# A change to a kernel

A Trainium2 kernel in raw Bass. Each change is traced through the code before it is run; then its result is given, and at the end why.

## The inputs

From the reference program:

~~~python
kernel_name = 'mk_xattn_seq_d4_seqx_r4_5462b0'
~~~

The reference program's inputs, by name, type and shape:

~~~text
x: float32 [64, 128, 256]
ctx_512: float32 [64, 128, 128]
fside_BxSxS_0: float32 [64, 128, 128]
L0_xattn_Wq: float32 [256, 256]
L0_xattn_bq: float32 [256]
L0_xattn_Wk: float32 [128, 256]
L0_xattn_bk: float32 [256]
L0_xattn_Wv: float32 [128, 256]
L0_xattn_bv: float32 [256]
L0_xattn_Wo: float32 [256, 256]
L0_xattn_bo: float32 [256]
L1_xattn_a_ln1_g: float32 [256]
L1_xattn_a_ln1_b: float32 [256]
L1_xattn_a_ln2_g: float32 [128]
L1_xattn_a_ln2_b: float32 [128]
L1_xattn_a_Wq: float32 [256, 256]
L1_xattn_a_bq: float32 [256]
L1_xattn_a_Wk: float32 [128, 256]
L1_xattn_a_bk: float32 [256]
L1_xattn_a_Wv: float32 [128, 256]
L1_xattn_a_bv: float32 [256]
L1_xattn_a_Wo: float32 [256, 256]
L1_xattn_a_bo: float32 [256]
L1_xattn_v_ln1_g: float32 [256]
L1_xattn_v_ln1_b: float32 [256]
L1_xattn_v_ln2_g: float32 [128]
L1_xattn_v_ln2_b: float32 [128]
L1_xattn_v_Wq: float32 [256, 256]
L1_xattn_v_bq: float32 [256]
L1_xattn_v_Wk: float32 [128, 256]
L1_xattn_v_bk: float32 [256]
L1_xattn_v_Wv: float32 [128, 256]
L1_xattn_v_bv: float32 [256]
L1_xattn_v_Wo: float32 [256, 256]
L1_xattn_v_bo: float32 [256]
L1_xattn_ln_g: float32 [256]
L1_xattn_ln_b: float32 [256]
L1_xattn_fc_W: float32 [256, 256]
L1_xattn_fc_b: float32 [256]
L2_xattn_Wq: float32 [256, 256]
L2_xattn_bq: float32 [256]
L2_xattn_Wk: float32 [128, 256]
L2_xattn_bk: float32 [256]
L2_xattn_Wv: float32 [128, 256]
L2_xattn_bv: float32 [256]
L2_xattn_gamma: float32 [256]
L2_xattn_beta: float32 [256]
L3_xattn_Wq: float32 [256, 256]
L3_xattn_bq: float32 [256]
L3_xattn_Wk: float32 [128, 256]
L3_xattn_bk: float32 [256]
L3_xattn_Wv: float32 [128, 256]
L3_xattn_bv: float32 [256]
L3_xattn_Wo: float32 [256, 256]
L3_xattn_bo: float32 [256]
~~~

## The kernel

This version passes the check below. Parts that the changes do not touch are left out, as marked.

~~~python
from contextlib import ExitStack
import concourse.bass as bass
from concourse import mybir
F32 = mybir.dt.float32
F32R = mybir.dt.float32r
ALU = mybir.AluOpType
ACT = mybir.ActivationFunctionType
AX = mybir.AxisListType
P = 128
D = 256
T = D // P
BATCH = 64
GROUP = 2
GROUPS = BATCH // GROUP
# ... lines 15 to 51 stand in the diff
LAYERS = {"L0": ["L0"], "L1": ["L1a", "L1v"], "L3": ["L3"]}
ATTENTIONS = ["L0", "L1a", "L1v", "L3"]
# ... lines 54 to 70 left out
class Queue:
    def __init__(self, marks, name):
        self.marks, self.name, self.items, self.reached = marks, name, [], {}
    def wait(self, step, group=0):
# ... lines 75 to 81 left out
    def op(self, method, *args, done=None, **kw):
        if done is None:
            self.items.append(lambda e: method(*args, **kw))
        else:
            sem = self.marks.raised(self.name, *done, 1)
            self.items.append(lambda e: method(*args, **kw).then_inc(sem, 1))
    def dma(self, method, dst, src, done):
        sem = self.marks.raised(done[0], *done, 16)
        self.items.append(lambda e: method(dst, src).then_inc(sem, 16))
# ... lines 91 to 95 left out
        self.banks, self.pe, self.marks = banks, pe, marks
        self.readers = [None] * len(banks)
    def take(self, step, group=0):
# ... lines 99 to 105 left out
def build(nc, ins, out):
    stack = ExitStack()
    with stack:
        marks = Marks(nc, stack)
        pe, act, dve, pool, sp = (Queue(marks, n) for n in ("pe", "act", "dve", "pool", "sp"))
        mm, tr = nc.tensor.matmul, nc.tensor.transpose
        def sb(name, shape, dtype=F32, where=stack):
            return where.enter_context(nc.sbuf_tensor(name, shape, dtype))
        def ring(name, copies, shape, dtype=F32):
            return [sb(f"{name}_{i}", shape, dtype) for i in range(copies)]
        banks = Banks([stack.enter_context(nc.psum_tensor(f"bank{i}", [P, 512], F32)) for i in range(BANKS)], pe, marks)
        ident = sb("ident", [P, P])
# ... lines 118 to 148 stand in the diff
            if k != "L2":
                xT_lo[k] = ring(f"xT_lo_{k}", [P, T, TOK], F32R)
            if k != "fc":
                prob[k] = ring(f"prob_{k}", [P, A[k] * GROUP, P])
# ... lines 153 to 158 stand in the diff
            layer_buffers(k)
        stats, mean_var, var_eps, rstd, shift = ({} for _ in range(5))
        for k, n in {"keys": A["L1"] * GROUP, "ln1": GROUP, "lnf": GROUP, "ln2": GROUP}.items():
            stats[k] = ring(f"stats_{k}", [P, n, 6])
# ... lines 163 to 169 stand in the diff
            total[k] = ring(f"total_{k}", [P, A[k] * GROUP])
            inv_total[k] = ring(f"inv_total_{k}", [P, A[k] * GROUP])
        stage, temp = {}, {}
        with ExitStack() as staging:
            for a in ATTENTIONS + ["L2"]:
                stage[a] = {"WqT": sb(f"WqT_{a}", [P, T, D], where=staging), "WkT": sb(f"WkT_{a}", [P, T, P], where=staging)}
# ... lines 176 to 192 stand in the diff
        layer_buffers("L3")
        x_res = ring("x_res", [P, GROUP, D])
        y = ring("y", [P, GROUP, D])
        def at(buffers, g):
            return buffers[g % len(buffers)]
# ... lines 198 to 202 left out
        def col(name, t=0, of=cols):
            n = COLS.index(name)
            return of[:, n, t:t + 1]
        def row(name, width=D):
# ... lines 207 to 223 left out
        def constants():
            pool.op(nc.gpsimd.memset, ident[:], 0.0, done=("zeroed", 0))
            pool.wait("zeroed")
            pool.op(nc.gpsimd.affine_select, out=ident[:], in_=ident[:], compare_op=ALU.not_equal, fill=1.0,
                    base=0, pattern=[[-1, P]], channel_multiplier=1, done=("ident", 0))
# ... lines 229 to 236 stand in the diff
            dve.wait("vectors")
            dve.op(v.tensor_scalar, scaled_cols[:].rearrange("p n t -> p (n t)"), cols[:].rearrange("p n t -> p (n t)"),
# ... lines 239 to 244 left out
        def replicate(a, name, what, n):
# ... lines 246 to 260 stand in the diff
            dve.wait(*produced)
            for i, scale in enumerate(scales):
# ... lines 263 to 307 left out
        def prep_m(a):
# ... lines 309 to 314 left out
            for n, (stationary, moving) in enumerate(terms):
                pe.op(mm, bank[:, 0:1], stationary, moving, start=n == 0, stop=n == len(terms) - 1, done=("prod_m", a))
# ... lines 317 to 324 stand in the diff
                terms += [(temp[a]["bv"][:, h, :], stage[a]["Wo"][:, h, :]) for h in range(T)]
                if a in LN_KEYS:
                    pe.wait("rep_b2", a)
                    pe.wait("N0", a)
                    terms += [(temp[a]["b2"][:], temp[a]["N0"][:])]
# ... lines 330 to 353 stand in the diff
            bank = banks.take("M2T")
# ... lines 355 to 357 left out
            act.wait("prod_M", "L2")
            act.op(nc.scalar.activation, M2T[:], bank[:, 0:D], ACT.Copy, scale=SCALE, done=("M2T", 0))
            bank = banks.take("k_bias2")
            for e in range(T):
                for h in range(T):
                    pe.op(mm, bank[:, e:e + 1], w["WqT"][:, h, e * P:(e + 1) * P], col("L2_bk", h, scaled_cols),
# ... lines 364 to 372 stand in the diff
            act.wait("spread")
            act.op(nc.scalar.activation, gamma_row[:], bank[:, 0:D], ACT.Copy, done=("gamma_row", 0))
# ... lines 375 to 386 left out
        held = {}
        def step(name):
            def keep(function):
# ... lines 390 to 396 stand in the diff
                    dve.op(v.tensor_copy, dst, src, done=done)
                elif name in ON_VECTOR:
                    dve.op(v.tensor_scalar, dst, src, bias, None, ALU.add, done=done)
                elif bias is None:
# ... lines 401 to 408 stand in the diff
            return f"{what}{g % len(ring)}"
        def split_evacuation(produced, hi_step, lo_step, hi, lo, freed_by):
            @step(hi_step)
            def _(g):
                engine = engine_of(hi_step)
                engine.wait(produced, g)
                engine.wait(freed_by, g - len(hi))
                evacuate(hi_step, g, [(flat(at(hi, g)), flat_like(held[produced, g], hi), None)])
            @step(lo_step)
            def _(g):
                dve.wait(hi_step, g)
                dve.wait(freed_by, g - len(lo))
                dve.op(v.tensor_tensor, flat(at(lo, g)), flat_like(held.pop((produced, g)), hi),
                       flat(at(hi, g)).bitcast(F32), ALU.subtract, done=(lo_step, g))
        def flat(tile):
            return tile[:] if len(tile.shape) == 2 else tile[:].rearrange("p a n -> p (a n)")
# ... lines 425 to 429 left out
        def transposed(k, src, after, freed_by):
            @step(f"T_{k}")
            def _(g):
                pe.wait(after(g), g)
# ... lines 434 to 442 left out
            else:
                @step(f"hi_{k}")
                def _(g):
                    engine = engine_of(f"hi_{k}")
                    engine.wait(f"T_{k}", g)
                    engine.wait(freed_by, g - len(xT_hi[k]))
                    evacuate(f"hi_{k}", g, [(flat(at(xT_hi[k], g)), held.pop((f"T_{k}", g))[:], None)])
        def blocks_transposed(produce, evacuated, n, src, after, dst, freed_by):
            @step(produce)
            def _(g):
                pe.wait(after(g), g)
                bank = held[produce, g] = banks.take(evacuated, g)
                for b, block in enumerate(blocks(bank, n)):
                    pe.op(tr, block, at(src, g)[:, b, :], ident[:], done=(produce, g) if b == n - 1 else None)
            @step(evacuated)
            def _(g):
                engine = engine_of(evacuated)
                engine.wait(produce, g)
                engine.wait(freed_by, g - len(dst))
                evacuate(evacuated, g, [(at(dst, g)[:], held.pop((produce, g))[:, 0:n * P], None)])
        def queries_and_scores(k, kT, after):
# ... lines 464 to 477 left out
            def _(g):
                engine = engine_of(f"q_{k}")
                engine.wait(f"Q_{k}", g)
                engine.wait("m", LAYERS[k][-1])
                engine.wait(f"S_{k}", g - len(qT[k]))
                bank = held.pop((f"Q_{k}", g))
                evacuate(f"q_{k}", g, [(at(qT[k], g)[:, i * TOK:(i + 1) * TOK], bank[:, i * TOK:(i + 1) * TOK],
# ... lines 485 to 497 stand in the diff
                dve.wait(f"S_{k}", g)
                dve.wait(f"exp_{k}", g - len(neg_max[k]))
                dve.op(v.tensor_reduce, at(neg_max[k], g)[:], held[f"S_{k}", g][:, 0:n * P].rearrange("p (b k) -> p b k", k=P),
                       AX.X, ALU.max, negate=True, done=(f"max_{k}", g))
            @step(f"exp_{k}")
            def _(g):
                act.wait(f"max_{k}", g)
                act.wait(freed_by, g - len(prob[k]))
                act.wait(f"inv_{k}", g - len(total[k]))
                for b, block in enumerate(blocks(held.pop((f"S_{k}", g)), n)):
                    act.op(nc.scalar.activation, at(prob[k], g)[:, b, :], block, ACT.Exp,
                           bias=at(neg_max[k], g)[:, b:b + 1], accum_out=at(total[k], g)[:, b:b + 1],
                           done=(f"exp_{k}", g) if b == n - 1 else None)
# ... lines 511 to 527 stand in the diff
                bank = held[f"O_{k}", g] = banks.take(f"oT_lo_{k}", g)
                n = A[k] * GROUP
                for b, (block, p) in enumerate(zip(blocks(bank, n), blocks(at(probT[k], g), n))):
# ... lines 531 to 571 stand in the diff
                st, mv = at(stats[k], g), at(mean_var[k], g)
                for w in after(g):
                    dve.wait(w, g)
                dve.wait(f"mv_{k}", g - len(stats[k]))
# ... lines 576 to 582 stand in the diff
                dve.wait(f"rstd_{k}", g - len(var_eps[k]))
                dve.op(v.tensor_scalar, at(var_eps[k], g)[:], mv[:, :, 1], eps, None, ALU.add, done=(f"ve_{k}", g))
            @step(f"rstd_{k}")
# ... lines 586 to 594 stand in the diff
                dve.wait(f"norm_{k}", g - len(shift[k]))
                dve.op(v.scalar_tensor_tensor, out=at(shift[k], g)[:], in0=at(mean_var[k], g)[:, :, 0], scalar=-1.0,
# ... lines 597 to 646 stand in the diff
            engine = engine_of("b2")
            engine.wait("B2", g)
            engine.wait("k_bias2")
# ... lines 650 to 674 stand in the diff
            products = []
            for b in range(GROUP):
                for t in range(T):
                    s = slice(b * P, (b + 1) * P)
# ... lines 679 to 685 stand in the diff
            pe.wait("hi_L2", g)
            pe.wait("b2", g)
            bank = held["S_L2", g] = banks.take("exp_L2", g)
            for b in range(GROUP):
                s = slice(b * P, (b + 1) * P)
# ... lines 691 to 720 stand in the diff
            sp.dma(nc.sync.dma_start, seqs(out, g), at(y, g)[:], done=(loaded("stored", y, g), g))
        order = [(STARTS[name] + g * PERIOD, g, name) for name in steps for g in range(GROUPS)]
        order += [(PREPARATIONS[name], -1, name) for name in preparations]
        for _, g, name in sorted(order):
# ... lines 725 to 728 left out
        for g in range(GROUPS - len(y), GROUPS):
            sp.wait(loaded("stored", y, g), g)
        block = stack.enter_context(nc.Block())
# ... lines 732 to 736 left out
def layout(inputs):
    import numpy as np
# ... lines 739 to 745 stand in the diff
        if a != "L2":
# ... lines 747 to 770 left out
    arrays = layout({n: np.asarray(a) for n, a in inputs.items()})
    ins = {n: nc.dram_tensor(f"in_{n}", a.shape, mybir.dt.from_np(a.dtype), kind="ExternalInput").ap()
           for n, a in arrays.items()}
# ... lines 774 to 777 left out
~~~

## The check

Each version is built for the chip and then run in the instruction-level simulator with its race detector on. The run must end, and the outputs must be finite and agree with the reference within bounds. A version can fail by a data race, a semaphore race, a deadlock, NaN or inf, wrong values, a read of memory that it has not written, or a refusal by the build. The simulator fills memory that was never written with NaN and refuses most reads of bytes that still belong to an earlier tile.

## Change 1, to the kernel above

~~~diff
--- before.py
+++ after.py
@@ -15,37 +15,37 @@
 TOK = GROUP * P
 BANKS = 8
 PERIOD = 184
-STARTS = {"load_x": -100, "load_ctx": -100, "load_side": -100, "T_L0": 26, "stats_keys": 30, "hi_L0": 33,
-          "rstd_keys": 47, "lo_L0": 51, "shift_keys": 59, "norm_keys": 62, "Q_L0": 85, "q_L0": 93, "T_ctx": 121,
-          "T_keys": 123, "t_ctx": 128, "S_L0": 133, "B2": 137, "t_keys": 145, "b2": 149, "max_L0": 153,
-          "exp_L0": 159, "V2": 165, "inv_L0": 170, "v2": 178, "prob_L0": 201, "PT_L0": 212, "pT_L0": 230,
-          "O_L0": 236, "oT_hi_L0": 245, "oT_lo_L0": 253, "OUT_L0": 292, "out_L0": 320, "stats_ln1": 328,
-          "rstd_ln1": 367, "shift_ln1": 379, "norm_ln1": 383, "T_L1": 396, "hi_L1": 415, "lo_L1": 422, "Q_L1": 431,
-          "q_L1": 446, "S_L1": 465, "max_L1": 493, "exp_L1": 501, "inv_L1": 517, "prob_L1": 544, "PT_L1": 560,
-          "pT_L1": 566, "O_L1": 595, "oT_hi_L1": 617, "oT_lo_L1": 624, "OUT_L1": 635, "out_L1": 653,
-          "stats_lnf": 661, "rstd_lnf": 675, "shift_lnf": 689, "norm_lnf": 692, "T_fc": 710, "hi_fc": 717,
-          "lo_fc": 734, "OUT_fc": 743, "out_fc": 760, "T_L2": 771, "hi_L2": 779, "S_L2": 786, "max_L2": 801,
-          "exp_L2": 807, "inv_L2": 816, "prob_L2": 821, "OUT_L2": 833, "out_L2": 847, "stats_ln2": 856,
-          "rstd_ln2": 870, "shift_ln2": 885, "norm_ln2": 890, "T_L3": 904, "x_res": 908, "hi_L3": 915,
-          "lo_L3": 923, "Q_L3": 943, "q_L3": 952, "S_L3": 958, "max_L3": 967, "exp_L3": 972, "inv_L3": 982,
-          "prob_L3": 998, "PT_L3": 1012, "pT_L3": 1017, "O_L3": 1027, "oT_hi_L3": 1037, "oT_lo_L3": 1042,
-          "OUT_L3": 1049, "out_L3": 1069, "store": 1078}
+STARTS = {"load_x": -100, "load_ctx": -100, "load_side": -100, "stats_keys": 26, "B2": 26, "x_bias": 42,
+          "hi_L0": 43, "b2": 68, "lo_L0": 79, "rstd_keys": 91, "shift_keys": 114, "norm_keys": 117, "Q_L0": 132,
+          "T_keys": 138, "q_L0": 140, "t_keys": 145, "S_L0": 155, "max_L0": 191, "exp_L0": 196, "PT_L0": 206,
+          "pT_L0": 211, "inv_L0": 212, "O_L0": 223, "oT_hi_L0": 235, "oT_lo_L0": 240, "OUT_L0": 270, "out_L0": 280,
+          "stats_ln1": 290, "rstd_ln1": 307, "shift_ln1": 319, "norm_ln1": 322, "T_L1": 334, "hi_L1": 343,
+          "lo_L1": 353, "Q_L1": 361, "q_L1": 376, "S_L1": 400, "max_L1": 429, "exp_L1": 439, "inv_L1": 458,
+          "prob_L1": 461, "PT_L1": 475, "pT_L1": 484, "O_L1": 491, "oT_hi_L1": 504, "oT_lo_L1": 514, "OUT_L1": 523,
+          "out_L1": 541, "x2_bias": 549, "T_fc": 549, "hi_fc": 557, "stats_lnf": 566, "lo_fc": 576,
+          "rstd_lnf": 579, "OUT_fc": 587, "out_fc": 608, "T_L2": 621, "hi_L2": 635, "S_L2": 642, "max_L2": 653,
+          "exp_L2": 661, "inv_L2": 670, "prob_L2": 692, "O_L2": 701, "sums_L2": 708, "oT_hi_L2": 710,
+          "x3_bias": 710, "oT_lo_L2": 722, "OUT_L2": 729, "out_L2": 746, "stats_ln2": 758, "rstd_ln2": 770,
+          "shift_ln2": 785, "norm_ln2": 792, "T_L3": 805, "x_res": 813, "hi_L3": 815, "lo_L3": 825, "Q_L3": 833,
+          "q_L3": 853, "S_L3": 859, "max_L3": 865, "exp_L3": 875, "inv_L3": 884, "PT_L3": 887, "pT_L3": 891,
+          "O_L3": 902, "oT_hi_L3": 909, "oT_lo_L3": 915, "OUT_L3": 926, "out_L3": 935, "store": 945}
 PREPARATIONS = {"load_first": -110, "constants": -109, "load_rest": 2, "keys_L0": 5, "products_L0": 6,
                 "vectors_L0": 7, "L2": 10, "keys_L1": 30, "products_L1": 50, "vectors_L1": 90, "keys_L3": 110,
                 "fc": 120, "products_L3": 140, "vectors_L3": 160}
-COPIES = {"x_in": 3, "ctx_in": 7, "side_in": 2, "ctxT": 5, "keys": 4, "keysT": 3, "V2": 4, "B2": 4, "x1": 3,
-          "x2": 1, "xhat_ln1": 1, "xhat_lnf": 1, "xhat_ln2": 1, "x3": 1, "x4": 1, "x_res": 2, "y": 2,
-          "xT_hi_L0": 1, "xT_lo_L0": 1, "prob_L0": 1, "neg_max_L0": 1, "total_L0": 1, "inv_total_L0": 1,
-          "qT_L0": 1, "probT_L0": 1, "oT_hi_L0": 1, "oT_lo_L0": 1, "xT_hi_L1": 1, "xT_lo_L1": 1, "prob_L1": 1,
-          "neg_max_L1": 1, "total_L1": 1, "inv_total_L1": 1, "qT_L1": 1, "probT_L1": 1, "oT_hi_L1": 1,
-          "oT_lo_L1": 1, "xT_hi_fc": 1, "xT_lo_fc": 1, "xT_hi_L2": 1, "prob_L2": 1, "neg_max_L2": 1, "total_L2": 1,
-          "inv_total_L2": 1, "xT_hi_L3": 1, "xT_lo_L3": 1, "prob_L3": 1, "neg_max_L3": 1, "total_L3": 1,
-          "inv_total_L3": 1, "qT_L3": 1, "probT_L3": 1, "oT_hi_L3": 1, "oT_lo_L3": 1, "stats_keys": 1,
-          "mean_var_keys": 1, "var_eps_keys": 1, "rstd_keys": 1, "shift_keys": 1, "stats_ln1": 1,
-          "mean_var_ln1": 1, "var_eps_ln1": 1, "rstd_ln1": 1, "shift_ln1": 1, "stats_lnf": 1, "mean_var_lnf": 1,
-          "var_eps_lnf": 1, "rstd_lnf": 1, "shift_lnf": 1, "stats_ln2": 1, "mean_var_ln2": 1, "var_eps_ln2": 1,
-          "rstd_ln2": 1, "shift_ln2": 1}
+COPIES = {"x_in": 2, "x_bias": 2, "x2_bias": 1, "token_sums": 1, "x3_bias": 1, "ctx_in": 6, "side_in": 2,
+          "keys": 3, "keysT": 2, "B2": 4, "x1": 2, "x2": 1, "xhat_ln1": 1, "xhat_ln2": 1, "x3": 1, "x4": 1,
+          "x_res": 1, "y": 2, "xT_hi_L0": 1, "xT_lo_L0": 1, "prob_L0": 1, "neg_max_L0": 1, "total_L0": 1,
+          "inv_total_L0": 1, "qT_L0": 1, "probT_L0": 1, "oT_hi_L0": 1, "oT_lo_L0": 1, "xT_hi_L1": 1, "xT_lo_L1": 1,
+          "prob_L1": 1, "neg_max_L1": 1, "total_L1": 1, "inv_total_L1": 1, "qT_L1": 1, "probT_L1": 1,
+          "oT_hi_L1": 1, "oT_lo_L1": 1, "xT_hi_fc": 1, "xT_lo_fc": 1, "xT_hi_L2": 1, "prob_L2": 1, "neg_max_L2": 1,
+          "total_L2": 1, "inv_total_L2": 1, "oT_hi_L2": 1, "oT_lo_L2": 1, "xT_hi_L3": 1, "xT_lo_L3": 1,
+          "prob_L3": 1, "neg_max_L3": 1, "total_L3": 1, "inv_total_L3": 1, "qT_L3": 1, "probT_L3": 1,
+          "oT_hi_L3": 1, "oT_lo_L3": 1, "stats_keys": 1, "mean_var_keys": 1, "var_eps_keys": 1, "rstd_keys": 1,
+          "shift_keys": 1, "stats_ln1": 1, "mean_var_ln1": 1, "var_eps_ln1": 1, "rstd_ln1": 1, "shift_ln1": 1,
+          "stats_lnf": 1, "mean_var_lnf": 1, "var_eps_lnf": 1, "rstd_lnf": 1, "stats_ln2": 1, "mean_var_ln2": 1,
+          "var_eps_ln2": 1, "rstd_ln2": 1, "shift_ln2": 1}
 ON_VECTOR = ()
+ON_SCALAR = ('prob_L1',)
 SCALE = float(D) ** -0.5
 EPS_L1 = 1e-5
 EPS_L2 = 1e-6
@@ -118,31 +118,35 @@
         minus_half = sb("minus_half", [P, 2 * GROUP])
         ones_r = sb("ones_r", [P, P], F32R)
         ones_row = sb("ones_row", [1, P])
+        ones_col = sb("ones_col", [P, 1])
+        mean_of_D = sb("mean_of_D", [P, P])
         cols = sb("cols", [P, len(COLS), T])
         scaled_cols = sb("scaled_cols", [P, len(COLS), T])
         gamma_row = sb("gamma_row", [P, D])
+        bias = {k: sb(f"bias_{k}", [P, D]) for k in ("L0", "fc", "L2v", "L3")}
         M_hi = {a: sb(f"M_hi_{a}", [P, T, P], F32R) for a in ATTENTIONS}
         M_lo = {a: sb(f"M_lo_{a}", [P, T, P], F32R) for a in ATTENTIONS}
         N_hi = {a: sb(f"N_hi_{a}", [P, D], F32R) for a in ATTENTIONS}
         N_lo = {a: sb(f"N_lo_{a}", [P, D], F32R) for a in ATTENTIONS}
         m_col = {a: sb(f"m_{a}", [P, 1]) for a in ATTENTIONS}
         F_hi, F_lo = sb("F_hi", [P, T, D], F32R), sb("F_lo", [P, T, D], F32R)
-        M2T, Wv2, k_bias2 = sb("M2T", [P, D]), sb("Wv2", [P, D]), sb("k_bias2", [P, T])
-        bias_hl = {k: sb(f"bias_{k}", [P, D], F32R) for k in ("L0", "L1", "fc", "L2v", "L3")}
+        M2T, k_bias2 = sb("M2T", [P, D]), sb("k_bias2", [P, T])
+        Wv2_hi, Wv2_lo = sb("Wv2_hi", [P, D], F32R), sb("Wv2_lo", [P, D], F32R)
+        bias_hl = sb("bias_hl", [P, D], F32R)
         def ring(name, shape, dtype=F32):
             return [sb(f"{name}_{i}", shape, dtype) for i in range(COPIES[name])]
         A = {k: len(LAYERS.get(k, [k])) for k in ("L0", "L1", "L2", "L3")}
-        x_in = ring("x_in", [P, GROUP, D])
-        ctx_in = ring("ctx_in", [P, GROUP, P])
+        x_in = ring("x_in", [P, 2, GROUP * D])
+        ctx_in = ring("ctx_in", [P, 2 * GROUP, P])
         side_in = ring("side_in", [P, GROUP, P])
-        ctxT = ring("ctxT", [P, TOK])
         keys = ring("keys", [P, A["L1"] * GROUP, P])
         keysT = ring("keysT", [P, A["L1"] * TOK])
-        V2 = ring("V2", [P, GROUP, D])
         B2 = ring("B2", [P, T, TOK])
         x1 = ring("x1", [P, GROUP, D])
         x2 = ring("x2", [P, GROUP, D])
-        xhat = {"ln1": ring("xhat_ln1", [P, GROUP, D]), "lnf": ring("xhat_lnf", [P, GROUP, D])}
+        x_bias = ring("x_bias", [P, GROUP, D])
+        x2_bias = ring("x2_bias", [P, GROUP, D])
+        xhat = {"ln1": ring("xhat_ln1", [P, GROUP, D])}
         xT_hi, xT_lo, qT, prob, probT, oT_hi, oT_lo = ({} for _ in range(7))
         def layer_buffers(k):
             xT_hi[k] = ring(f"xT_hi_{k}", [P, T, TOK], F32 if k == "L2" else F32R)
@@ -153,6 +157,7 @@
             if k in LAYERS:
                 qT[k] = ring(f"qT_{k}", [P, A[k] * TOK])
                 probT[k] = ring(f"probT_{k}", [P, A[k] * TOK])
+            if k != "fc":
                 oT_hi[k] = ring(f"oT_hi_{k}", [P, A[k] * TOK], F32R)
                 oT_lo[k] = ring(f"oT_lo_{k}", [P, A[k] * TOK], F32R)
         for k in ("L0", "L1", "fc"):
@@ -163,7 +168,8 @@
             mean_var[k] = ring(f"mean_var_{k}", [P, n, 2])
             var_eps[k] = ring(f"var_eps_{k}", [P, n])
             rstd[k] = ring(f"rstd_{k}", [P, n])
-            shift[k] = ring(f"shift_{k}", [P, n])
+            if k != "lnf":
+                shift[k] = ring(f"shift_{k}", [P, n])
         neg_max, total, inv_total = {}, {}, {}
         for k in A:
             neg_max[k] = ring(f"neg_max_{k}", [P, A[k] * GROUP])
@@ -176,17 +182,20 @@
                 if a != "L2":
                     stage[a]["WvT"] = sb(f"WvT_{a}", [P, T, P], where=staging)
                     stage[a]["Wo"] = sb(f"Wo_{a}", [P, T, D], where=staging)
-            fcW = sb("fcW", [P, T, D], where=staging)
+            fcW, fc_gained, fc_centred = (sb(n, [P, T, D], where=staging) for n in ("fcW", "fc_gained", "fc_centred"))
+            Wv2 = sb("Wv2", [P, D], where=staging)
+            bias_hi = sb("bias_hi", [P, D], F32R, where=staging)
             rows = sb("rows", [1, len(ROWS), D], where=staging)
             for a in ATTENTIONS + ["fc"]:
-                temp[a] = {"bv": sb(f"rep_bv_{a}", [P, T, P], where=staging), "hi": sb(f"bias_hi_{a}", [P, D], F32R, where=staging)}
+                temp[a] = {"bv": sb(f"rep_bv_{a}", [P, T, P], where=staging)}
             for a in ("L1a", "L1v"):
                 temp[a]["N0"] = sb(f"N0_{a}", [P, D], where=staging)
                 temp[a]["b2"] = sb(f"rep_b2_{a}", [P, P], where=staging)
             for a in ("L1a", "L1v", "L3"):
                 temp[a]["M0"] = sb(f"M0_{a}", [P, T, P], where=staging)
-            temp["L2v"] = {"hi": sb("bias_hi_L2v", [P, D], F32R, where=staging)}
         x3 = ring("x3", [P, GROUP, D])
+        token_sums = ring("token_sums", [P, GROUP])
+        x3_bias = ring("x3_bias", [P, GROUP, D])
         x4 = ring("x4", [P, GROUP, D])
         xhat["ln2"] = ring("xhat_ln2", [P, GROUP, D])
         layer_buffers("L2")
@@ -229,8 +238,9 @@
             pool.op(nc.gpsimd.memset, minus_half[:], -0.5)
             pool.op(nc.gpsimd.memset, ones_r[:].bitcast(F32), 1.0)
             pool.op(nc.gpsimd.memset, ones_row[:], 1.0)
-            for k in bias_hl:
-                pool.op(nc.gpsimd.memset, bias_hl[k][:].bitcast(F32), 0.0, done=("constants", 0))
+            pool.op(nc.gpsimd.memset, ones_col[:], 1.0)
+            pool.op(nc.gpsimd.memset, mean_of_D[:], 1.0 / D)
+            pool.op(nc.gpsimd.memset, bias_hl[:].bitcast(F32), 0.0, done=("constants", 0))
             pe.wait("constants")
             dve.wait("constants")
             act.wait("constants")
@@ -246,15 +256,17 @@
             for t in range(n):
                 pool.op(nc.gpsimd.tensor_copy, temp[a][what][:, t, :] if n > 1 else temp[a][what][:],
                         col(name, t).to_broadcast([P, P]), done=(f"rep_{what}", a))
-        def bias_row(key, a, bank, produced):
+        def bias_row(key, bank, produced):
             act.wait(*produced)
+            if key != "L1":
+                act.op(nc.scalar.activation, bias[key][:], bank[:, 0:D], ACT.Copy, done=("bias", key))
+                return
+            act.op(nc.scalar.activation, bias_hi[:], bank[:, 0:D], ACT.Copy, done=("bias_hi", key))
+            act.op(nc.scalar.activation, bias_hl[0:1, :], bank[0:1, 0:D], ACT.Copy, done=("bias_hl", key))
             dve.wait(*produced)
-            hi = temp[a]["hi"]
-            act.op(nc.scalar.activation, hi[:], bank[:, 0:D], ACT.Copy, done=("bias_hi", key))
-            act.op(nc.scalar.activation, bias_hl[key][0:1, :], bank[0:1, 0:D], ACT.Copy, done=("bias_hl", key))
             dve.wait("bias_hi", key)
-            dve.op(v.tensor_tensor, bias_hl[key][32:33, :], bank[32:33, 0:D], hi[32:33, :].bitcast(F32), ALU.subtract,
-                   done=("bias_lo", key))
+            dve.op(v.tensor_tensor, bias_hl[32:33, :], bank[32:33, 0:D], bias_hi[32:33, :].bitcast(F32), ALU.subtract,
+                   done=("bias", key))
         def split_product(hi, lo, bank, produced, name, a, scales):
             width = D // len(scales)
             act.wait(*produced)
@@ -317,8 +329,7 @@
             act.wait("prod_m", a)
             act.op(nc.scalar.activation, m_col[a][:], bank[:, 0:1], ACT.Copy, done=("m", a))
         def prep_bias(key, attentions, extra):
-            last = attentions[-1]
-            bank = banks.take("bias_lo", key)
+            bank = banks.take("bias", key)
             terms = []
             for a in attentions:
                 pe.wait("rep_bv", a)
@@ -330,24 +341,31 @@
             terms += [(ones_row[:], row(r)) for r in extra]
             for n, (stationary, moving) in enumerate(terms):
                 pe.op(mm, bank[:, 0:D], stationary, moving, start=n == 0, stop=n == len(terms) - 1, done=("prod_n", key))
-            bias_row(key, last, bank, ("prod_n", key))
+            bias_row(key, bank, ("prod_n", key))
         def prep_fc():
             replicate("fc", "fc_b", "bv", T)
+            act.wait("w_fc")
+            for t in range(T):
+                act.op(nc.scalar.activation, fc_gained[:, t, :], fcW[:, t, :], ACT.Copy, scale=col("fc_g", t), done=("fc_gained", 0))
             pe.wait("w_fc")
             pe.wait("rep_bv", "fc")
-            bank = banks.take("bias_lo", "fc")
+            bank = banks.take("bias", "fc")
             terms = [(temp["fc"]["bv"][:, t, :], fcW[:, t, :]) for t in range(T)] + [(ones_row[:], row("fc_bias"))]
             for n, (stationary, moving) in enumerate(terms):
                 pe.op(mm, bank[:, 0:D], stationary, moving, start=n == 0, stop=n == len(terms) - 1, done=("prod_n", "fc"))
-            act.wait("w_fc")
-            dve.wait("w_fc")
+            bias_row("fc", bank, ("prod_n", "fc"))
+            pe.wait("fc_gained")
+            bank = banks.take("fc_centred")
             for t in range(T):
-                act.op(nc.scalar.activation, F_hi[:, t, :], fcW[:, t, :], ACT.Copy, scale=col("fc_g", t), done=("F_hi", 0))
+                pe.op(mm, bank[:, 0:D], mean_of_D[:], fc_gained[:, t, :], start=t == 0, stop=t == T - 1, done=("fc_mean", 0))
+            dve.wait("fc_mean")
+            for t in range(T):
+                dve.op(v.tensor_tensor, fc_centred[:, t, :], fc_gained[:, t, :], bank[:, 0:D], ALU.subtract,
+                       done=("fc_centred", 0))
+            act.wait("fc_centred")
+            act.op(nc.scalar.activation, F_hi[:], fc_centred[:], ACT.Copy, done=("F_hi", 0))
             dve.wait("F_hi")
-            for t in range(T):
-                dve.op(v.scalar_tensor_tensor, out=F_lo[:, t, :], in0=fcW[:, t, :], scalar=col("fc_g", t),
-                       in1=F_hi[:, t, :].bitcast(F32), op0=ALU.mult, op1=ALU.subtract, done=("F_lo", 0))
-            bias_row("fc", "fc", bank, ("prod_n", "fc"))
+            dve.op(v.tensor_tensor, F_lo[:], fc_centred[:], F_hi[:].bitcast(F32), ALU.subtract, done=("F_lo", 0))
         def prep_L2():
             w = stage["L2"]
             pe.wait("w_L2")
@@ -364,9 +382,13 @@
                           start=h == 0, stop=h == T - 1, done=("prod_m", "L2"))
             act.wait("prod_m", "L2")
             act.op(nc.scalar.activation, k_bias2[:], bank[:, 0:T], ACT.Copy, done=("k_bias2", 0))
-            bank = banks.take("bias_lo", "L2v")
+            bank = banks.take("bias", "L2v")
             pe.op(mm, bank[:, 0:D], ones_row[:], row("L2_bv"), start=True, stop=True, done=("prod_n", "L2"))
-            bias_row("L2v", "L2v", bank, ("prod_n", "L2"))
+            bias_row("L2v", bank, ("prod_n", "L2"))
+            act.wait("w_L2")
+            act.op(nc.scalar.activation, Wv2_hi[:], Wv2[:], ACT.Copy, done=("Wv2_hi", 0))
+            dve.wait("Wv2_hi")
+            dve.op(v.tensor_tensor, Wv2_lo[:], Wv2[:], Wv2_hi[:].bitcast(F32), ALU.subtract, done=("N_lo", "L2"))
         def prep_gamma():
             bank = banks.take("gamma_row")
             pe.op(mm, bank[:, 0:D], ones_row[:], row("L3_g1"), start=True, stop=True, done=("spread", 0))
@@ -390,7 +412,7 @@
                 steps[name] = function
                 return function
             return keep
-        def evacuate(name, g, pieces, last=True):
+        def evacuate(name, g, pieces):
             for i, (dst, src, bias) in enumerate(pieces):
                 done = (name, g) if i == len(pieces) - 1 else None
                 if name in ON_VECTOR and bias is None:
@@ -401,8 +423,8 @@
                     act.op(nc.scalar.activation, dst, src, ACT.Copy, done=done)
                 else:
                     act.op(nc.scalar.activation, dst, src, ACT.Identity, bias=bias, done=done)
-        def engine_of(name):
-            return dve if name in ON_VECTOR else act
+        def engine_of(name, usual=act):
+            return dve if name in ON_VECTOR else act if name in ON_SCALAR else usual
         def blocks(bank, n):
             return [bank[:, b * P:(b + 1) * P] for b in range(n)]
         def loaded(what, ring, g):
@@ -485,13 +507,13 @@
                                         m_col[a][:, 0:1]) for i, a in enumerate(LAYERS[k])])
             @step(f"S_{k}")
             def _(g):
-                pe.wait(after, g)
+                pe.wait(after(g), g)
                 pe.wait(f"q_{k}", g)
                 bank = held[f"S_{k}", g] = banks.take(f"exp_{k}", g)
                 n = A[k] * GROUP
-                for b, (block, q, c) in enumerate(zip(blocks(bank, n), blocks(at(qT[k], g), n), blocks(at(kT, g), n))):
+                for b, (block, q, c) in enumerate(zip(blocks(bank, n), blocks(at(qT[k], g), n), blocks(kT(g), n))):
                     pe.op(mm, block, q, c, start=True, stop=True, done=(f"S_{k}", g) if b == n - 1 else None)
-        def softmax(k, freed_by):
+        def softmax(k, freed_by, divided_by):
             n = A[k] * GROUP
             @step(f"max_{k}")
             def _(g):
@@ -511,17 +533,26 @@
             @step(f"inv_{k}")
             def _(g):
                 dve.wait(f"exp_{k}", g)
-                dve.wait(f"prob_{k}", g - len(inv_total[k]))
+                dve.wait(divided_by, g - len(inv_total[k]))
                 dve.op(v.reciprocal, at(inv_total[k], g)[:], at(total[k], g)[:], done=(f"inv_{k}", g))
+            if divided_by != f"prob_{k}":
+                return
             @step(f"prob_{k}")
             def _(g):
-                pool.wait(f"inv_{k}", g)
+                engine = engine_of(f"prob_{k}", pool)
+                engine.wait(f"inv_{k}", g)
                 p = at(prob[k], g)
                 for b in range(n):
-                    pool.op(nc.gpsimd.tensor_scalar, p[:, b, :], p[:, b, :], at(inv_total[k], g)[:, b:b + 1], 1.0,
-                            ALU.mult, ALU.mult, done=(f"prob_{k}", g) if b == n - 1 else None)
-        def attended(k, natural):
-            blocks_transposed(f"PT_{k}", f"pT_{k}", A[k] * GROUP, prob[k], lambda g: f"prob_{k}", probT[k], f"O_{k}")
+                    done = (f"prob_{k}", g) if b == n - 1 else None
+                    scale = at(inv_total[k], g)[:, b:b + 1]
+                    if engine is act:
+                        act.op(nc.scalar.activation, p[:, b, :], p[:, b, :], ACT.Copy, scale=scale, done=done)
+                    elif engine is dve:
+                        dve.op(v.tensor_scalar, p[:, b, :], p[:, b, :], scale, None, ALU.mult, done=done)
+                    else:
+                        pool.op(nc.gpsimd.tensor_scalar, p[:, b, :], p[:, b, :], scale, 1.0, ALU.mult, ALU.mult, done=done)
+        def attended(k, natural, after):
+            blocks_transposed(f"PT_{k}", f"pT_{k}", A[k] * GROUP, prob[k], lambda g: after, probT[k], f"O_{k}")
             @step(f"O_{k}")
             def _(g):
                 pe.wait(f"pT_{k}", g)
@@ -531,41 +562,55 @@
                     pe.op(mm, block, at(natural, g)[:, b, :], p, start=True, stop=True,
                           done=(f"O_{k}", g) if b == n - 1 else None)
             split_evacuation(f"O_{k}", f"oT_hi_{k}", f"oT_lo_{k}", oT_hi[k], oT_lo[k], f"OUT_{k}")
-        def wide_bias(key, bank):
-            pe.wait("bias_hl", key)
-            pe.wait("bias_lo", key)
-            pe.op(mm, bank[:], ones_r[:], bias_hl[key][:].unsqueeze(1).to_broadcast([P, GROUP, D]),
-                  start=True, stop=False)
-        def project(k):
+        def project(k, weights):
             @step(f"OUT_{k}")
             def _(g):
                 bank = held[f"OUT_{k}", g] = banks.take(f"out_{k}", g)
-                for a in LAYERS[k]:
+                for a, _, _ in weights:
                     pe.wait("N_lo", a)
-                wide_bias(k, bank)
+                if k == "L1":
+                    pe.wait("bias", "L1")
+                    pe.op(mm, bank[:], ones_r[:], bias_hl[:].unsqueeze(1).to_broadcast([P, GROUP, D]), start=True, stop=False)
                 pe.wait(f"oT_lo_{k}", g)
                 hi, lo = at(oT_hi[k], g), at(oT_lo[k], g)
                 products = []
                 for b in range(GROUP):
-                    for i, a in enumerate(LAYERS[k]):
+                    for i, (_, N_h, N_l) in enumerate(weights):
                         s = slice((i * GROUP + b) * P, (i * GROUP + b + 1) * P)
-                        products += [(b, hi[:, s], N_hi[a][:]), (b, hi[:, s], N_lo[a][:]), (b, lo[:, s], N_hi[a][:])]
-                accumulate(f"OUT_{k}", g, bank, products)
-        def accumulate(name, g, bank, products):
+                        products += [(b, hi[:, s], N_h[:]), (b, hi[:, s], N_l[:]), (b, lo[:, s], N_h[:])]
+                accumulate(f"OUT_{k}", g, bank, products, opened=k == "L1")
+        def N_of(k):
+            return [(a, N_hi[a], N_lo[a]) for a in LAYERS[k]]
+        def accumulate(name, g, bank, products, opened=False):
             for n, (b, stationary, moving) in enumerate(products):
-                last = n == len(products) - 1
-                pe.op(mm, bank[:, b * D:(b + 1) * D], stationary, moving, start=False, stop=last,
-                      done=(name, g) if last else None)
-        def residual(k, add, after, dst, freed_by):
+                first = not opened and (n == 0 or products[n - 1][0] != b)
+                last = n == len(products) - 1 or (not opened and products[n + 1][0] != b)
+                pe.op(mm, bank[:, b * D:(b + 1) * D], stationary, moving, start=first,
+                      stop=last, done=(name, g) if n == len(products) - 1 else None)
+        def residual(k, add, after, dst, freed_by, scale=None):
             @step(f"out_{k}")
             def _(g):
                 dve.wait(f"OUT_{k}", g)
-                dve.wait(after(g), g)
+                dve.wait(after, g)
                 for r in freed_by(g - len(dst)):
                     dve.wait(r, g - len(dst))
-                dve.op(v.tensor_tensor, flat(at(dst, g)), held.pop((f"OUT_{k}", g))[:], flat(at(add, g)), ALU.add,
-                       done=(f"out_{k}", g))
-        def layernorm(k, sources, after, dst, eps, freed_by):
+                bank = held.pop((f"OUT_{k}", g))
+                if scale is None:
+                    dve.op(v.tensor_tensor, flat(at(dst, g)), bank[:], flat(at(add, g)), ALU.add, done=(f"out_{k}", g))
+                    return
+                for b in range(GROUP):
+                    dve.op(v.scalar_tensor_tensor, out=at(dst, g)[:, b, :], in0=bank[:, b * D:(b + 1) * D],
+                           scalar=at(scale, g)[:, b:b + 1], in1=at(add, g)[:, b, :], op0=ALU.mult, op1=ALU.add,
+                           done=(f"out_{k}", g) if b == GROUP - 1 else None)
+        def plus_row(name, key, src, view, after, dst, freed_by):
+            @step(name)
+            def _(g):
+                pool.wait("bias", key)
+                pool.wait(after(g), g)
+                pool.wait(freed_by, g - len(dst))
+                pool.op(nc.gpsimd.tensor_tensor, at(dst, g)[:], view(at(src, g)),
+                        bias[key][:].unsqueeze(1).to_broadcast([P, GROUP, D]), ALU.add, done=(name, g))
+        def moments(k, sources, after, eps, mean_read_by, rstd_read_by):
             tiles = [(ring, b) for ring in sources for b in range(GROUP)]
             @step(f"stats_{k}")
             def _(g):
@@ -576,7 +621,7 @@
                 for n, (src, b) in enumerate(tiles):
                     dve.op(v.bn_stats, st[:, n, :], at(src, g)[:, b, :], done=(f"st_{k}", g) if n == len(tiles) - 1 else None)
                 dve.wait(f"st_{k}", g)
-                dve.wait(f"shift_{k}", g - len(mean_var[k]))
+                dve.wait(mean_read_by, g - len(mean_var[k]))
                 for n in range(len(tiles)):
                     dve.op(v.bn_aggr, mv[:, n, :], st[:, n, :], done=(f"mv_{k}", g) if n == len(tiles) - 1 else None)
                 dve.wait(f"mv_{k}", g)
@@ -586,9 +631,11 @@
             def _(g):
                 pool.wait(f"ve_{k}", g)
                 pool.wait("constants")
-                pool.wait(f"shift_{k}", g - len(rstd[k]))
+                pool.wait(rstd_read_by, g - len(rstd[k]))
                 pool.op(nc.gpsimd.tensor_tensor, at(rstd[k], g)[:], at(var_eps[k], g)[:], minus_half[:, 0:len(tiles)],
                         ALU.pow, done=(f"rstd_{k}", g))
+        def layernorm(k, sources, after, dst, freed_by):
+            tiles = [(ring, b) for ring in sources for b in range(GROUP)]
             @step(f"shift_{k}")
             def _(g):
                 dve.wait(f"rstd_{k}", g)
@@ -597,50 +644,50 @@
                        in1=at(rstd[k], g)[:], op0=ALU.mult, op1=ALU.mult, done=(f"shift_{k}", g))
             @step(f"norm_{k}")
             def _(g):
-                engine, method = (dve, v.tensor_scalar) if f"norm_{k}" in ON_VECTOR else (pool, nc.gpsimd.tensor_scalar)
+                engine = engine_of(f"norm_{k}", pool)
                 for w in after(g):
                     engine.wait(w, g)
                 engine.wait(f"shift_{k}", g)
                 for r in freed_by:
                     engine.wait(r, g - len(dst))
                 for n, (src, b) in enumerate(tiles):
-                    engine.op(method, at(dst, g)[:, n, :], at(src, g)[:, b, :], at(rstd[k], g)[:, n:n + 1],
-                              at(shift[k], g)[:, n:n + 1], ALU.mult, ALU.add,
-                              done=(f"norm_{k}", g) if n == len(tiles) - 1 else None)
+                    done = (f"norm_{k}", g) if n == len(tiles) - 1 else None
+                    to, of = at(dst, g)[:, n, :], at(src, g)[:, b, :]
+                    scale, offset = at(rstd[k], g)[:, n:n + 1], at(shift[k], g)[:, n:n + 1]
+                    if engine is act:
+                        act.op(nc.scalar.activation, to, of, ACT.Identity, bias=offset, scale=scale, done=done)
+                    else:
+                        method = v.tensor_scalar if engine is dve else nc.gpsimd.tensor_scalar
+                        engine.op(method, to, of, scale, offset, ALU.mult, ALU.add, done=done)
         def seqs(tensor, g):
             return tensor[g * GROUP:(g + 1) * GROUP].rearrange("b p e -> p b e")
-        def group_load(what, source, ring, freed_by):
+        def group_load(what, ring, freed_by):
             @step(f"load_{what}")
             def _(g):
-                sp.wait(freed_by, g - len(ring))
-                sp.dma(nc.sync.dma_start, at(ring, g)[:], seqs(ins[source], g), done=(loaded(what, ring, g), g))
-        group_load("x", "x", x_in, "out_L0")
-        group_load("ctx", "ctx", ctx_in, "O_L3")
-        group_load("side", "side", side_in, "norm_keys")
-        blocks_transposed("T_ctx", "t_ctx", GROUP, ctx_in, lambda g: loaded("ctx", ctx_in, g), ctxT, "S_L3")
-        layernorm("keys", [ctx_in, side_in], lambda g: [loaded("ctx", ctx_in, g), loaded("side", side_in, g)],
-                  keys, EPS_L1, ["O_L1"])
+                for r in freed_by:
+                    sp.wait(r, g - len(ring))
+                tile = at(ring, g)[:].rearrange("p a n -> p (a n)")
+                sp.dma(nc.sync.dma_start, tile, ins[what][g], done=(loaded(what, ring, g), g))
+        def x_loaded(g):
+            return loaded("x", x_in, g)
+        def ctx_loaded(g):
+            return loaded("ctx", ctx_in, g)
+        group_load("x", x_in, ["x_bias", "lo_L0"])
+        group_load("ctx", ctx_in, ["O_L3"])
+        group_load("side", side_in, ["norm_keys"])
+        def ctxT(g):
+            return at(ctx_in, g)[:, GROUP:2 * GROUP, :].rearrange("p b n -> p (b n)")
+        moments("keys", [ctx_in, side_in], lambda g: [ctx_loaded(g), loaded("side", side_in, g)], EPS_L1,
+                "shift_keys", "norm_keys")
+        layernorm("keys", [ctx_in, side_in], lambda g: [ctx_loaded(g), loaded("side", side_in, g)], keys, ["O_L1"])
         blocks_transposed("T_keys", "t_keys", A["L1"] * GROUP, keys, lambda g: "norm_keys", keysT, "S_L1")
-        @step("V2")
-        def _(g):
-            pe.wait("t_ctx", g)
-            bank = held["V2", g] = banks.take("v2", g)
-            pe.wait("w_L2")
-            wide_bias("L2v", bank)
-            accumulate("V2", g, bank, [(b, c, Wv2[:]) for b, c in enumerate(blocks(at(ctxT, g), GROUP))])
-        @step("v2")
-        def _(g):
-            engine = engine_of("v2")
-            engine.wait("V2", g)
-            engine.wait("OUT_L2", g - len(V2))
-            evacuate("v2", g, [(flat(at(V2, g)), held.pop(("V2", g))[:], None)])
         @step("B2")
         def _(g):
-            pe.wait("t_ctx", g)
+            pe.wait(ctx_loaded(g), g)
             bank = held["B2", g] = banks.take("b2", g)
             pe.wait("M2T")
             for e in range(T):
-                pe.op(mm, bank[:, e * TOK:(e + 1) * TOK], M2T[:, e * P:(e + 1) * P], at(ctxT, g)[:], start=True, stop=True,
+                pe.op(mm, bank[:, e * TOK:(e + 1) * TOK], M2T[:, e * P:(e + 1) * P], ctxT(g), start=True, stop=True,
                       done=("B2", g) if e == T - 1 else None)
         @step("b2")
         def _(g):
@@ -650,25 +697,39 @@
             engine.wait("S_L2", g - len(B2))
             bank = held.pop(("B2", g))
             evacuate("b2", g, [(at(B2, g)[:, e, :], bank[:, e * TOK:(e + 1) * TOK], k_bias2[:, e:e + 1]) for e in range(T)])
-        transposed("L0", x_in, lambda g: loaded("x", x_in, g), "Q_L0")
-        queries_and_scores("L0", ctxT, "t_ctx")
-        softmax("L0", "PT_L0")
-        attended("L0", ctx_in)
-        project("L0")
-        residual("L0", x_in, lambda g: loaded("x", x_in, g), x1, lambda g: ["norm_ln1", "out_L1"])
-        layernorm("ln1", [x1], lambda g: ["out_L0"], xhat["ln1"], EPS_L1, ["T_L1"])
+        plus_row("x_bias", "L0", x_in, lambda tile: tile[:, 0, :].rearrange("p (b d) -> p b d", d=D), x_loaded, x_bias, "out_L0")
+        @step("hi_L0")
+        def _(g):
+            act.wait(x_loaded(g), g)
+            act.wait("Q_L0", g - len(xT_hi["L0"]))
+            act.op(nc.scalar.activation, flat(at(xT_hi["L0"], g)), at(x_in, g)[:, 1, :], ACT.Copy, done=("hi_L0", g))
+        @step("lo_L0")
+        def _(g):
+            engine, method = (dve, v.tensor_tensor) if "lo_L0" in ON_VECTOR else (pool, nc.gpsimd.tensor_tensor)
+            engine.wait(x_loaded(g), g)
+            engine.wait("hi_L0", g)
+            engine.wait("Q_L0", g - len(xT_lo["L0"]))
+            engine.op(method, flat(at(xT_lo["L0"], g)), at(x_in, g)[:, 1, :], flat(at(xT_hi["L0"], g)).bitcast(F32),
+                   ALU.subtract, done=("lo_L0", g))
+        queries_and_scores("L0", ctxT, ctx_loaded)
+        softmax("L0", "PT_L0", "out_L0")
+        attended("L0", ctx_in, "exp_L0")
+        project("L0", N_of("L0"))
+        residual("L0", x_bias, "x_bias", x1, lambda g: ["norm_ln1", "out_L1"], inv_total["L0"])
+        moments("ln1", [x1], lambda g: ["out_L0"], EPS_L1, "shift_ln1", "norm_ln1")
+        layernorm("ln1", [x1], lambda g: ["out_L0"], xhat["ln1"], ["T_L1"])
         transposed("L1", xhat["ln1"], lambda g: "norm_ln1", "Q_L1")
-        queries_and_scores("L1", keysT, "t_keys")
-        softmax("L1", "PT_L1")
-        attended("L1", keys)
-        project("L1")
-        residual("L1", x1, lambda g: "out_L0", x2, lambda g: ["norm_lnf", "out_fc"])
-        layernorm("lnf", [x2], lambda g: ["out_L1"], xhat["lnf"], EPS_L1, ["T_fc"])
-        transposed("fc", xhat["lnf"], lambda g: "norm_lnf", "OUT_fc")
+        queries_and_scores("L1", lambda g: at(keysT, g), lambda g: "t_keys")
+        softmax("L1", "PT_L1", "prob_L1")
+        attended("L1", keys, "prob_L1")
+        project("L1", N_of("L1"))
+        residual("L1", x1, "out_L0", x2, lambda g: ["x2_bias", "T_fc"])
+        moments("lnf", [x2], lambda g: ["out_L1"], EPS_L1, "ve_lnf", "out_fc")
+        plus_row("x2_bias", "fc", x2, lambda tile: tile[:], lambda g: "out_L1", x2_bias, "out_fc")
+        transposed("fc", x2, lambda g: "out_L1", "OUT_fc")
         @step("OUT_fc")
         def _(g):
             bank = held["OUT_fc", g] = banks.take("out_fc", g)
-            wide_bias("fc", bank)
             pe.wait("F_lo")
             pe.wait("lo_fc", g)
             hi, lo = at(xT_hi["fc"], g), at(xT_lo["fc"], g)
@@ -679,7 +740,7 @@
                     products += [(b, hi[:, t, s], F_hi[:, t, :]), (b, hi[:, t, s], F_lo[:, t, :]),
                                  (b, lo[:, t, s], F_hi[:, t, :])]
             accumulate("OUT_fc", g, bank, products)
-        residual("fc", x2, lambda g: "out_L1", x3, lambda g: ["T_L2", "out_L2"])
+        residual("fc", x2_bias, "x2_bias", x3, lambda g: ["T_L2", "x3_bias"], rstd["lnf"])
         transposed("L2", x3, lambda g: "out_fc", "S_L2")
         @step("S_L2")
         def _(g):
@@ -691,30 +752,55 @@
                 for e in range(T):
                     pe.op(mm, bank[:, s], at(B2, g)[:, e, s], at(xT_hi["L2"], g)[:, e, s], start=e == 0, stop=e == T - 1,
                           done=("S_L2", g) if b == GROUP - 1 and e == T - 1 else None)
-        softmax("L2", "OUT_L2")
-        @step("OUT_L2")
+        softmax("L2", "O_L2", "prob_L2")
+        @step("O_L2")
         def _(g):
             pe.wait("prob_L2", g)
-            pe.wait("v2", g)
-            bank = held["OUT_L2", g] = banks.take("out_L2", g)
+            bank = held["O_L2", g] = banks.take("oT_lo_L2", g)
             for b in range(GROUP):
-                pe.op(mm, bank[:, b * D:(b + 1) * D], at(prob["L2"], g)[:, b, :], at(V2, g)[:, b, :],
-                      start=True, stop=True, done=("OUT_L2", g) if b == GROUP - 1 else None)
-        residual("L2", x3, lambda g: "out_fc", x4, lambda g: ["norm_ln2"])
-        layernorm("ln2", [x4], lambda g: ["out_L2"], xhat["ln2"], EPS_L2, ["T_L3", "x_res"])
+                p = at(prob["L2"], g)[:, b, :]
+                pe.op(mm, bank[:, b * P:(b + 1) * P], at(ctx_in, g)[:, b, :], p, start=True, stop=True)
+                pe.op(mm, bank[:, TOK + b:TOK + b + 1], p, ones_col[:], start=True, stop=True,
+                      done=("O_L2", g) if b == GROUP - 1 else None)
+        @step("sums_L2")
+        def _(g):
+            act.wait("O_L2", g)
+            act.wait("x3_bias", g - len(token_sums))
+            act.op(nc.scalar.activation, at(token_sums, g)[:], held["O_L2", g][:, TOK:TOK + GROUP], ACT.Copy,
+                   done=("sums_L2", g))
+        split_evacuation("O_L2", "oT_hi_L2", "oT_lo_L2", oT_hi["L2"], oT_lo["L2"], "OUT_L2")
+        @step("x3_bias")
+        def _(g):
+            dve.wait("bias", "L2v")
+            dve.wait("out_fc", g)
+            dve.wait("sums_L2", g)
+            for b in range(GROUP):
+                dve.op(v.scalar_tensor_tensor, out=at(x3_bias, g)[:, b, :], in0=bias["L2v"][:],
+                        scalar=at(token_sums, g)[:, b:b + 1], in1=at(x3, g)[:, b, :], op0=ALU.mult, op1=ALU.add,
+                        done=("x3_bias", g) if b == GROUP - 1 else None)
+        project("L2", [("L2", Wv2_hi, Wv2_lo)])
+        residual("L2", x3_bias, "x3_bias", x4, lambda g: ["norm_ln2"])
+        moments("ln2", [x4], lambda g: ["out_L2"], EPS_L2, "shift_ln2", "norm_ln2")
+        layernorm("ln2", [x4], lambda g: ["out_L2"], xhat["ln2"], ["T_L3", "x_res"])
         @step("x_res")
         def _(g):
+            pool.wait("gamma_row")
+            pool.wait("bias", "L3")
             pool.wait("norm_ln2", g)
-            pool.wait("gamma_row")
             pool.wait("out_L3", g - len(x_res))
-            pool.op(nc.gpsimd.tensor_tensor, at(x_res, g)[:], at(xhat["ln2"], g)[:],
-                    gamma_row[:].unsqueeze(1).to_broadcast([P, GROUP, D]), ALU.mult, done=("x_res", g))
+            def every(row):
+                return row[:].unsqueeze(1).to_broadcast([P, GROUP, D])
+            pool.op(nc.gpsimd.tensor_tensor, at(x_res, g)[:], at(xhat["ln2"], g)[:], every(gamma_row), ALU.mult,
+                    done=("x_gamma", g))
+            pool.wait("x_gamma", g)
+            pool.op(nc.gpsimd.tensor_tensor, at(x_res, g)[:], at(x_res, g)[:], every(bias["L3"]), ALU.add,
+                    done=("x_res", g))
         transposed("L3", xhat["ln2"], lambda g: "norm_ln2", "Q_L3")
-        queries_and_scores("L3", ctxT, "t_ctx")
-        softmax("L3", "PT_L3")
-        attended("L3", ctx_in)
-        project("L3")
-        residual("L3", x_res, lambda g: "x_res", y, lambda g: [loaded("stored", y, g)])
+        queries_and_scores("L3", ctxT, ctx_loaded)
+        softmax("L3", "PT_L3", "out_L3")
+        attended("L3", ctx_in, "exp_L3")
+        project("L3", N_of("L3"))
+        residual("L3", x_res, "x_res", y, lambda g: [loaded("stored", y, g)], inv_total["L3"])
         @step("store")
         def _(g):
             sp.wait("out_L3", g)
@@ -739,7 +825,12 @@
     def name(a, what):
         layer, side = a[:2], a[2:]
         return f"{layer}_xattn_{side + '_' if side else ''}{what}"
-    arrays = {"x": inputs["x"], "ctx": inputs["ctx_512"], "side": inputs["fside_BxSxS_0"]}
+    def grouped(a, axes):
+        return a.reshape(GROUPS, GROUP, *a.shape[1:]).transpose(0, *axes).reshape(GROUPS, P, -1)
+    x, ctx = inputs["x"], inputs["ctx_512"]
+    arrays = {"x": np.concatenate([grouped(x, (2, 1, 3)), grouped(x.reshape(BATCH, P, T, P), (4, 3, 1, 2))], axis=2),
+              "ctx": np.concatenate([grouped(ctx, (2, 1, 3)), grouped(ctx, (3, 1, 2))], axis=2),
+              "side": grouped(inputs["fside_BxSxS_0"], (2, 1, 3))}
     for a in ATTENTIONS + ["L2"]:
         arrays[f"{a}_WqT"] = inputs[name(a, "Wq")].T
         arrays[f"{a}_WkT"] = inputs[name(a, "Wk")].T
~~~

### Trace

1. The diff, hunk by hunk.
- Tables: new `STARTS` and `COPIES`. `x_bias`, `x2_bias`, `x3_bias`, `O_L2` and `sums_L2` appear; `shift_lnf`, `norm_lnf`, `V2` and `ctxT` go. `ON_SCALAR` names `prob_L1`.
- Buffers: `x_in` is [P, 2, 512] and `ctx_in` [P, 4, P], now holding host-transposed halves. There are fp32 `bias` rows, one `bias_hl`, and `Wv2_hi`/`Wv2_lo`. `Wv2`, `fc_gained`, `fc_centred` and `bias_hi` go to staging. `token_sums` and `x3_bias` follow staging.
- Preparations: `bias_row` keeps the hi/lo form for L1 only; fc weights are mean-centred; `Wv2` is split.
- Softmax: division moves to `out_L0` and `out_L3`, and `prob_L1` to ACT.
- Projection: `project` and `accumulate` open their own groups, and `residual` gains `scale`.
- Layernorm is split into `moments` and `layernorm`; lnf keeps only `moments`.
- Loads: x and ctx arrive in both orientations; `load_x` is freed by `x_bias` and `lo_L0`.
- L2: token sums and a late `Wv2` product. `x_res` adds the L3 bias. The host layout is regrouped.

2. Layout. `grouped(x.reshape(BATCH, P, T, P), (4, 3, 1, 2))` gives axes (group, feature, t, sequence, token), flattened to T*TOK = 512 per partition. `hi_L0` copies `x_in[:, 1, :]` into a [P, T, TOK] tile flat, so the indices match. For ctx, `(3, 1, 2)` gives feature, sequence, token, as `ctxT` expects.

3. Reuse of `x_in`. Readers are `x_bias` (Pool), `hi_L0` (ACT) and `lo_L0` (Pool). The load waits for `x_bias` and `lo_L0`, and `engine.wait("hi_L0", g)` in `lo_L0` covers ACT. `ctx_in` is held until `O_L3`, behind every PE reader in program order; the key normalisation reaches it through `t_keys` and `S_L1`.

4. Does OUT_L1 read `bias_hl` row 0 before ACT wrote it? `pe.wait("bias", "L1")` covers the DVE write of row 32, and DVE waited for `bias_hi`, not `bias_hl`. But PE has passed `pe.wait(f"q_{k}", g)` in `S_L1` (start 465), and `q_L1` is ACT work issued long after `vectors_L1` (90). ACT is strict FIFO, so row 0 is written.

5. Is the fc algebra right? `mean_of_D` holds 1/D and the two matmuls sum over both t halves, so every bank row is the column mean of the gained weights. `fc_centred` subtracts it, so x2 @ F equals (x2 − mean) @ G. The missing factor is rstd per token, which `residual("fc", ..., rstd["lnf"])` applies. The values agree, provided rstd is there.

6. L2. `O_L2` puts ctx.T @ p in columns 0 to 255, and p.T @ ones in columns 256 and 257. Each is a single `start`/`stop` matmul, so clearing has_written bits harms no open group. `x3_bias` is bias × sums + x3, the old V2 bias term. `sums_L2` (708) reads the bank on ACT before `oT_hi_L2` (710), and `oT_lo_L2` waits for that, so the bank is released after all reads. The `token_sums` slot is guarded by `act.wait("x3_bias", g - 1)`.

7. Staging reuse. `x3` is first written by `out_fc` of group 0, at 608, after `OUT_fc` (PE, behind `F_lo` and all preparations, the last at 160) and after `x2_bias` (Pool). ACT staging reads are ahead of `hi_fc`, which `OUT_fc` needs through `lo_fc`. This closes.

8. New pointer scalars in `residual`. It reads `at(scale, g)[:, b:b + 1]` and waits only for `OUT_{k}`, `after` and `freed_by`. For L0 the scalar is `inv_total`, written by DVE in `inv_L0` (212). `OUT_L0` waits for `oT_lo_L0` (240), a later DVE step, so the write is complete. For L3, `inv_L3` (884) and `oT_lo_L3` (915) close it the same way.

9. For fc the scalar is `rstd_lnf`, written by Pool: `pool.op(nc.gpsimd.tensor_tensor, at(rstd[k], g)[:] ... ALU.pow, done=(f"rstd_{k}", g))`. Which wait orders this write before `out_fc`? `after` is `"x2_bias"`, a Pool step at 549; `rstd_lnf` is at 579. In Pool's queue the awaited mark comes before the write, so it proves nothing. `OUT_fc` waits for `F_lo`, `lo_fc` (576) and its bank's older reader; `lo_fc` derives from `T_fc` and `hi_fc`, not from the moments. Formerly `shift_lnf` carried `dve.wait(f"rstd_{k}", g)`; for lnf no such step remains.

10. Could another wait close it transitively? For group g ≥ 1, `shift_ln2` of group g−1 falls at 785 − 184 = 601 relative to group g, and waits for `rstd_ln2` of g−1 at 770 − 184 = 586. That Pool step follows `rstd_lnf` (579), so DVE at 608 is ordered, by accident of the schedule. A middle group and the last are therefore covered.

11. For group 0 there is no group −1. Steps issued in 579 to 608:
- group 0: `rstd_lnf` 579, `OUT_fc` 587;
- group 1 (395 to 424): `S_L1` at 584;
- group 2 (211 to 240): `pT_L0` 579, `inv_L0` 580, `O_L0` 591, `oT_hi_L0` 603, and `oT_lo_L0` 608, which sorts after `out_fc` of group 0;
- group 3 (27 to 56): `x_bias` 594 and `hi_L0` 595.

The only Pool steps are `rstd_lnf` and `x_bias`. `x_bias` of group 3 is awaited by `out_L0` of group 3 and a later load, both after 608. `inv_L0` waits for `exp_L0` and `out_L0`. None waits for Pool at or past `rstd_lnf`. The wait in the moments step on `rstd_lnf` is for g − 1, which helps only the next group. The omitted `transposed` lines issue at 549 to 576, ahead of 579.

12. So in group 0 the DVE read of `rstd_lnf_0` and Pool's write of it are unordered. In time Pool may well finish first, since `OUT_fc` has twelve matmuls to do, so values may be right; the missing edge remains either way.

13. Remaining places. `x3_bias` overwrites its single slot after `out_L2` of the previous group, and DVE's `stats_ln2` has waited for that `out_L2`. `x2` is freed by `x2_bias` and `T_fc`, with `stats_lnf` on the writing engine and itself awaited through `st_lnf`. ACT's `Copy` with a pointer scale for `prob_L1` is legal. In `x_res`, the in-place Pool add waits for `x_gamma`.

14. Weighing. The one fault found is the unordered Pool write and DVE read of `rstd_lnf` in group 0, present on every schedule and seen by a race detector whatever the timing. An unwritten read would need Pool to be late, so it ranks below. The forecast is a data race.

Verdict before the run: it fails with a data race (chance of passing: 6 in 100).

### Result

The version failed with a data race.

~~~text
RaceCondition: Single-core race (core 0)
READ(rstd_lnf_0) without proper synchronization with prior op WRITE(rstd_lnf_0) which is Pool instruction #54, but this READ is only synchronized with Pool instructions through #53.
Prior Instruction I-9366 :  PL TensorTensor wait:S[s_dve]>=59 out=[dt.float32@rstd_lnf_0_set:[[2, 128], [1, 2]]] in=[dt.float32@var_eps_lnf_0_set:[[2, 128], [1, 2]], dt.float32@minus_half_set:[[4, 128], [1, 2]]] op=AluOpType.pow  update:S[s_pool]++1
Current Instruction I-6610 : DVE TensorScalarPtr wait:S[s_pool]>=32 out=[dt.float32@x3_0_set:[[512, 128], [1, 256]]] in=[dt.float32@bank1_set:[[512, 128], [1, 256]], dt.float32@rstd_lnf_0_set:[[2, 128], [1, 1]], dt.float32@x2_bias_0_set:[[512, 128], [1, 256]]] op0=AluOpType.mult reverse0=False op1=AluOpType.add reverse1=False apply_transpose=False is_tensor_scalar_addr=False is_scalar_tensor_tensor=True is_tensor_tensor_scan=False negate_second_output=False 
~~~

## Trying a fix

Step 9 found this fault and step 12 its group: the WRITE(rstd_lnf_0) is Pool instruction #54, `ALU.pow`; the READ is the DVE instruction of `out_fc` that writes `x3_0`. Its `wait:S[s_pool]>=32` orders it only through #53. `out_fc` needs its own wait for `rstd_lnf`.

~~~diff
--- before.py
+++ after.py
@@ -588,9 +588,11 @@
                 pe.op(mm, bank[:, b * D:(b + 1) * D], stationary, moving, start=first,
                       stop=last, done=(name, g) if n == len(products) - 1 else None)
-        def residual(k, add, after, dst, freed_by, scale=None):
+        def residual(k, add, after, dst, freed_by, scale=None, scaled_by=None):
             @step(f"out_{k}")
             def _(g):
                 dve.wait(f"OUT_{k}", g)
                 dve.wait(after, g)
+                if scaled_by is not None:
+                    dve.wait(scaled_by, g)
                 for r in freed_by(g - len(dst)):
                     dve.wait(r, g - len(dst))
@@ -741,5 +743,5 @@
                                  (b, lo[:, t, s], F_hi[:, t, :])]
             accumulate("OUT_fc", g, bank, products)
-        residual("fc", x2_bias, "x2_bias", x3, lambda g: ["T_L2", "x3_bias"], rstd["lnf"])
+        residual("fc", x2_bias, "x2_bias", x3, lambda g: ["T_L2", "x3_bias"], rstd["lnf"], "rstd_lnf")
         transposed("L2", x3, lambda g: "out_fc", "S_L2")
         @step("S_L2")
~~~

The new wait names the Pool step that writes the scalar, in every group, so the order no longer leans on `shift_ln2` of the previous group. No cycle arises: `rstd_lnf` is issued at 579, before `out_fc` at 608, and waits only for earlier steps. `out_L0` and `out_L3` read a scalar that DVE wrote and that `oT_lo` closes. No memory is added. The remaining risk is a second race, or a bounds failure, that the early stop hid. Chance of passing: 86 in 100.

The patched version passed the check.

The run confirms the forecast: the wait for `rstd_lnf` closes the race, and no second fault showed in the check; the patched version was not run on a chip. The patch is a cure, since DVE now waits for the scalar's own writer in every group. It gives up no part of the change, only the freedom to start `out_fc` before `rstd_lnf` ends. The printed code shows no other place to mend.

## Why change 1 failed

The rule that decides the case is that a cross-engine read needs a wait that covers its producer; it comes from the skill pages. Before the change, `shift_lnf` held `dve.wait(f"rstd_{k}", g)`, which put DVE behind Pool's `pow`.

A chip is exposed too: the Trainium skill (the architecture overview) says engines synchronize only through semaphores and calls unsynced access a real hazard. Whether Pool would in fact be late is not run.

The trace in hindsight. Steps 9 to 11 decided it, and they hold. Recounted, 584, 591, 594, 595 and 603 are right.

Step 4 is false in "`S_L1` (start 465)": 465 is the old table's value and the new one is 400, as step 11's 584 = 400 + 184 uses. Its conclusion survives, because `q_L1` at 376 is still far behind `vectors_L1` at 90.

Step 10's accidental cover for later groups (601 and 586 before 608) agrees with the tables but is not run alone. Step 9 leans on left-out lines of `transposed` for what `lo_fc` waits for; step 11 needs only their start times. The result settles the doubt about group 0, and the patched version needs no cover from a neighbouring group.

To carry over. When a layernorm step is folded away and its scale becomes an operand of a later step on another engine, check that some wait, direct or through a chain of other waits, orders the new reader after the scale's writer. A wait on an earlier instruction of the writer's queue does not cover it, and the first group must be traced separately because later groups may be ordered by a neighbouring group's waits.
